# A change to a kernel

A Trainium2 kernel in raw Bass. Each change is traced through the code before it is run; then its result is given, and at the end why.

## The inputs

From the reference program:

~~~python
kernel_name = 'mk_gnn_ffn_d1_gnn_r32_0107b0'
~~~

The reference program's inputs, by name, type and shape:

~~~text
x: float32 [625, 256]
src: int32 [20000]
dst: int32 [20000]
L0_gnn_W0: float32 [512, 256]
L0_gnn_b0: float32 [256]
L0_gnn_W1: float32 [512, 256]
L0_gnn_b1: float32 [256]
L0_gnn_W2: float32 [512, 256]
L0_gnn_b2: float32 [256]
L0_gnn_Wf: float32 [1024, 256]
L0_gnn_bf: float32 [256]
L0_ffn_Wg: float32 [256, 8]
L0_ffn_bg: float32 [8]
L0_ffn_W1: float32 [8, 256, 512]
L0_ffn_b1: float32 [8, 512]
L0_ffn_W2: float32 [8, 512, 256]
L0_ffn_b2: float32 [8, 256]
~~~

## The kernel

This version passes the check below. Parts that the changes do not touch are left out, as marked.

~~~python
import concourse.bass as bass
from concourse import mybir
from contextlib import ExitStack
import numpy as np
NODES = 625
EDGES = 20000
D = 256
LEVELS = 3
EXPERTS = 8
HID = 512
EPS = 1e-5
P = 128
NT = -(-NODES // P)
NPAD = NT * P
LAST = NODES - (NT - 1) * P
KC = D // P
HC = HID // P
EP = 125
ET = EDGES // EP
EH = 2
EQ = ET // EH
assert EP * ET == EDGES and EQ * EH == ET and EQ <= P
CT = 4
CHUNKS = ET // CT
UNROLL = 8
RING = 4
TURNS = CHUNKS // UNROLL
WD = 36
AW = NPAD + WD
MAX_PASSES = -(-NODES // WD)
LOW = 32
BR = LOW + LEVELS + 1
KEY = 1024
assert 2 * CT * EP < 4096
SEGMENTS = [0, 2, 4, TURNS]
SEG_TILES = [[0, 1], [2], [3, 4]]
WARM_DEGREE, WARM_NORM, WARM_GATE, WARM_ROUTE, WARM_GATHER = 10, 12, 4, 10, 24
MAX_TILES = (2 * NODES + EXPERTS * (P - 1)) // P
MIN_PAIRS = -(-2 * NODES // P) // 2
MAX_PAIRS = MAX_TILES // 2
SLOT_TILES = 2 * (MAX_PAIRS + 2)
SPARE = NODES
def build(nc, x, src, dst, W, B, Wf, bf, Wg, bg, W1, b1, W2, b2, out):
    f32, f32r = mybir.dt.float32, mybir.dt.float32r
    bf16, i32, i16, u32 = mybir.dt.bfloat16, mybir.dt.int32, mybir.dt.int16, mybir.dt.uint32
    ALU = mybir.AluOpType
    ACT = mybir.ActivationFunctionType
    AX = mybir.AxisListType
    ds = bass.ds
    ctx = ExitStack()
    with ctx:
        def sb(name, shape, dt, scope=ctx):
            return scope.enter_context(nc.sbuf_tensor(name, shape, dt))
        def sem(name):
            return ctx.enter_context(nc.semaphore(name))
# ... lines 56 to 61 left out
        ident = sb("ident", [P, P], f32)
# ... lines 63 to 67 left out
        std = sb("std", [P, NT], f32)
        rstd = sb("rstd", [P, NT], f32)
        var_eps = sb("var_eps", [P, NT], f32)
        newton = sb("newton", [P, NT], f32)
        iota_lo = sb("iota_lo", [P, P, CT], i16)
        gnn = ExitStack()
        w_stage = sb("w_stage", [P, 3, KC, D], f32, gnn)
        w_hi = sb("w_hi", [P, 2, KC, 3 * D], f32r, gnn)
        w_lo = sb("w_lo", [P, 2, KC, 3 * D], f32r, gnn)
# ... lines 77 to 121 left out
        ffn = ExitStack()
        b1_bc = sb("b1_bc", [P, EXPERTS, HID], f32, ffn)
        b2_bc = sb("b2_bc", [P, EXPERTS, D], f32, ffn)
        xc = sb("xc", [P, NT, D], f32, ffn)
# ... lines 126 to 144 left out
        slot_of = sb("slot_of", [P, 2, NT], f32, ffn)
        slot_i = sb("slot_i", [P, 2, NT], i32, ffn)
        pos_i = sb("pos_i", [P, 2, NT], i32, ffn)
        pos_f = sb("pos_f", [P, 2, NT], f32, ffn)
        slot_1 = sb("slot_1", [P, 2, NT], f32, ffn)
        from_tile = sb("from_tile", [P, 2, SLOT_TILES, NT], f32, ffn)
        in_tile = sb("in_tile", [P, 2, SLOT_TILES, NT], f32, ffn)
        hot_pos = sb("hot_pos", [P, SLOT_TILES, NT], f32, ffn)
        tile_start = sb("tile_start", [P, SLOT_TILES, NT], f32, ffn)
        pair_pos = sb("pair_pos", [P, 2, NT], f32, ffn)
        row_id = sb("row_id", [P, NT], f32, ffn)
        hot_place = sb("hot_place", [P, 2, NT, P], f32r, ffn)
        row_in_tile = sb("row_in_tile", [P, 2, SLOT_TILES, NT], f32r, ffn)
        spare_row = sb("spare_row", [P, 1], f32, ffn)
        unused = sb("unused", [P, SLOT_TILES], f32, ffn)
        row_of = sb("row_of", [P, SLOT_TILES], i32, ffn)
        row_now = sb("row_now", [P, 2], i32, ffn)
        iota_s = sb("iota_s", [P, SLOT_TILES], f32, ffn)
        past = sb("past", [1, SLOT_TILES, EXPERTS], f32, ffn)
        owner = sb("owner", [1, SLOT_TILES + 1], f32, ffn)
        owner_i = sb("owner_i", [1, SLOT_TILES + 1], i32, ffn)
        pairs_i = sb("pairs_i", [1, 2], i32, ffn)
        iota_p = sb("iota_p", [P, P], f32, ffn)
        hot_slot = sb("hot_slot", [P, NT, 2 * P], f32r, ffn)
        xt = sb("xt", [P, KC, 2 * P], f32, ffn)
        h_pre = sb("h_pre", [P, HID], f32, ffn)
        h_act = sb("h_act", [P, HID], f32, ffn)
        h_t = sb("h_t", [P, HC, P], f32, ffn)
        warm = sb("warm", [P, NT], f32, ffn)
        y_sb = sb("y_sb", [P, 2, D], f32, ffn)
        ffn.close()
        bank = [ctx.enter_context(nc.psum_tensor(f"bank{i}", [P, 512], f32)) for i in range(2)]
        cnt_ps = ctx.enter_context(nc.psum_tensor("cnt_ps", [P, 1024], f32))
        bank += [cnt_ps[:, 0:512], cnt_ps[:, 512:1024]]
        bank += [ctx.enter_context(nc.psum_tensor("bank4", [P, 512], f32))]
        g_ps = [ctx.enter_context(nc.psum_tensor(f"g_ps{i}", [P, 512], f32)) for i in range(3)]
        def g_tile(t):
            return g_ps[t // 2][:, (t % 2) * D:(t % 2) * D + D]
# ... lines 183 to 243 left out
        score_ps = sem("score_ps")
        both_ready = sem("both_ready")
        prefix_ps = sem("prefix_ps")
        pair_taken = sem("pair_taken")
        hot_ready = sem("hot_ready")
        gathered = sem("gathered")
        xt_ready = sem("xt_ready")
        up_done = sem("up_done")
        pre_ready = sem("pre_ready")
        act_ready = sem("act_ready")
# ... lines 254 to 258 left out
        row_pairs_ready = sem("row_pairs_ready")
        row_ps = sem("row_ps")
        rows_ready = sem("rows_ready")
        row_taken = sem("row_taken")
        y_scattered = sem("y_scattered")
        y_landed = sem("y_landed")
        all_scattered = sem("all_scattered")
        pool_turn = sem("pool_turn")
        x1_stored = sem("x1_stored")
        block = ctx.enter_context(nc.Block())
        x_rows = x[0:(NT - 1) * P, :].rearrange("(t p) d -> p t d", p=P)
        HALVES = [(0, 3 * P), (3 * P, NPAD)]
        Z_OUT = [(h, c) for h in range(2) for c in range(KC)]
        Z_ORDER = (2, 3, 0, 1)
        def part(i):
            (h, c) = Z_OUT[i]
            return slice(*HALVES[h]), c
        def z_bank(i):
            return bank[i][:, 0:HALVES[Z_OUT[i][0]][1] - HALVES[Z_OUT[i][0]][0]]
        def rdeg_bank(h):
            return (bank[4][:, 0:HALVES[0][1]], g_ps[2][:, D:2 * D])[h]
        YS_ORDER = (3, 4, 0, 1, 2)
        def ys_bank(l, j):
            return bank[(4, 2, 3)[j % 3] if l == 0 else (4, 0, 1)[j % 3]][:, 0:D]
        DVE_ADDS = [(u, slice(0, NPAD)) for u in range(NT - 2)] + [(NT - 2, slice(0, NPAD // 2))]
        POOL_ADDS = [(NT - 1, slice(0, NPAD)), (NT - 2, slice(NPAD // 2, NPAD))]
        def gather_ps():
            return bank[0].rearrange("p (k s) -> p k s", k=KC)
        def pairs(eng):
            return eng.value_load(pairs_i[0:1, 0:1], min_val=MIN_PAIRS, max_val=MAX_PAIRS)
        def odd_tile(eng):
            return eng.value_load(pairs_i[0:1, 1:2], min_val=0, max_val=1)
        def expert_of(eng, s):
            return eng.value_load(owner_i[0:1, ds(s, 1)], min_val=0, max_val=EXPERTS - 1)
        def pane(c):
            return bank[c % 2][:, 0:NT * WD].rearrange("p (n w) -> p n w", n=NT)
        def pass_end(eng):
            return eng.value_load(meta_i[0:1, 0:1], min_val=2, max_val=MAX_PASSES + 1)
        def general(eng):
            return eng.value_load(meta_i[0:1, 1:2], min_val=0, max_val=1)
        def window_start(eng, c):
            return eng.value_load(base_i[0:1, ds(c, 1)], min_val=0, max_val=NPAD)
        @block.sync
        def _(sp):
            sp.dma_start(dst_nat[:], dst.rearrange("(j q e) -> q j e", j=EH, e=EP)).then_inc(edges_in, 16)
            sp.dma_start(src_nat[:], src.rearrange("(j q e) -> q j e", j=EH, e=EP)).then_inc(edges_in, 16)
            sp.dma_start(dst_chunk[:], dst.rearrange("(c e) -> c e", c=CHUNKS)).then_inc(chunks_in, 16)
            sp.wait_ge(x_zeroed, 1)
            sp.dma_start(x_sb[:, 0:NT - 1, :], x_rows).then_inc(x_in, 16)
            sp.dma_start(x_sb[0:LAST, NT - 1, :], x[(NT - 1) * P:NODES, :]).then_inc(x_in, 16)
            sp.wait_ge(b_zeroed, 1)
            for i, b in enumerate(B + [bf]):
                for row in (i, LOW + i):
                    sp.dma_start(b_rows[row:row + 1, :], b.unsqueeze(0)).then_inc(small_in, 16)
            for l in range(LEVELS + 1):
                if l:
                    sp.wait_ge(w_split, l)
                if l < LEVELS:
                    sp.dma_start(w_stage[:, 0:2, :, :],
                                 W[l].rearrange("(h k p) d -> p h k d", h=2, k=KC)).then_inc(w_in[l], 16)
                sp.dma_start(w_stage[:, 2, :, :],
                             Wf[l * D:(l + 1) * D, :].rearrange("(k p) d -> p k d", k=KC)).then_inc(w_in[l], 16)
            sp.dma_start(wg_sb[:], Wg.rearrange("(k p) e -> p k e", k=KC)).then_inc(ffn_w_in, 16)
            sp.dma_start(bg_bc[:], bg.partition_broadcast(P)).then_inc(ffn_w_in, 16)
            for e in range(EXPERTS):
                sp.dma_start(w1_sb[:, e, :, :], W1[e].rearrange("(k p) h -> p k h", k=KC)).then_inc(ffn_w_in, 16)
                sp.dma_start(w2_sb[:, e, :, :], W2[e].rearrange("(k p) d -> p k d", k=HC)).then_inc(ffn_w_in, 16)
            sp.wait_ge(x1_ready, NT)
            sp.dma_start(out[0:(NT - 1) * P, :].rearrange("(t p) d -> p t d", p=P), x1_sb[:, 0:NT - 1, :])\
                .then_inc(x1_stored, 16)
            sp.dma_start(out[(NT - 1) * P:NODES, :], x1_sb[0:LAST, NT - 1, :]).then_inc(x1_stored, 16)
            sp.dma_start(out[SPARE:, :], x1_sb[:, 0, :]).then_inc(x1_stored, 16)
            for e in range(EXPERTS):
                sp.dma_start(b1_bc[:, e, :], b1[e].partition_broadcast(P)).then_inc(ffn_b_in, 16)
            sp.dma_start(b2_bc[:], b2.rearrange("e d -> (e d)").partition_broadcast(P)
                         .rearrange("p (e d) -> p e d", e=EXPERTS)).then_inc(ffn_b_in, 16)
            sp.wait_ge(all_scattered, 1)
        @block.gpsimd
        def _(pool):
            n = [0]
            def chain(ins):
                n[0] += 1
                ins.then_inc(pool_chain, 1)
                pool.wait_ge(pool_chain, n[0])
# ... lines 343 to 362 left out
            pool.tensor_tensor(row_pick[:], ident[0:BR, 0:LEVELS + 1].unsqueeze(2).broadcast_to((BR, LEVELS + 1, P)),
                               ident[0:BR, LOW:LOW + LEVELS + 1].unsqueeze(2).broadcast_to((BR, LEVELS + 1, P)),
                               ALU.add).then_inc(b_ready, 1)
            pool.wait_ge(small_in, 16 * 2 * (LEVELS + 1))
            chain(pool.tensor_copy(b_split[:], b_rows[:]))
# ... lines 368 to 370 left out
            for l in range(LEVELS):
                pool.tensor_tensor(b_level[:, l, :], b_split[:].bitcast(f32),
                                   row_pick[:, l, 0:1].bitcast(f32).broadcast_to((BR, D)), ALU.mult).then_inc(b_ready, 1)
                pool.wait_ge(b_ready, 3 + l)
            def split_weights(l):
                r = l % 2
                pool.wait_ge(w_in[l], 32 if l < LEVELS else 16)
                if l >= 2:
                    pool.wait_ge(z_done if l - 2 < LEVELS else g_done, 4 * (l - 1))
                parts = [(2, w_stage[:, 2, :, :])]
                if l < LEVELS:
                    chain(pool.tensor_tensor(w_stage[:, 0, :, :], w_stage[:, 0, :, :], w_stage[:, 1, :, :], ALU.subtract))
                    parts = [(0, w_stage[:, 1, :, :]), (1, w_stage[:, 0, :, :]), (2, w_stage[:, 2, :, :])]
                for i, part in parts:
                    pool.tensor_copy(w_hi[:, r, :, i * D:(i + 1) * D], part).then_inc(pool_chain, 1)
                    n[0] += 1
                pool.wait_ge(pool_chain, n[0])
                for i, part in parts:
                    pool.tensor_tensor(w_lo[:, r, :, i * D:(i + 1) * D], part,
                                       w_hi[:, r, :, i * D:(i + 1) * D].bitcast(f32), ALU.subtract)\
                        .then_inc(pool_chain, 1)
                    n[0] += 1
                pool.wait_ge(pool_chain, n[0])
                pool.sem_inc(w_split, 1)
# ... lines 395 to 397 left out
            for i, (u, cols) in enumerate(POOL_ADDS):
                pool.tensor_tensor(a_hi[:, u, cols], a_hi[:, u, cols].bitcast(f32), a_f[:, u, cols], ALU.add)\
                    .then_inc(a_added_pool, 1)
                pool.wait_ge(a_added_pool, i + 1)
            for l in range(2, LEVELS + 1):
                split_weights(l)
            pool.wait_ge(x1_ready, NT)
            pool.iota(iota_e[:], pattern=[[0, NT], [1, EXPERTS]], base=0, channel_multiplier=0,
                      allow_small_or_imprecise_dtypes=True).then_inc(ffn_consts, 1)
            pool.iota(node_id[:], pattern=[[P, NT]], base=0, channel_multiplier=1,
                      allow_small_or_imprecise_dtypes=True).then_inc(ffn_consts, 1)
            pool.memset(zeros_e[:], 0.0).then_inc(ffn_consts, 1)
            pool.iota(row_id[:], pattern=[[P, NT]], base=1, channel_multiplier=1,
                      allow_small_or_imprecise_dtypes=True).then_inc(ffn_consts, 1)
            pool.iota(iota_s[:], pattern=[[1, SLOT_TILES]], base=0, channel_multiplier=0,
                      allow_small_or_imprecise_dtypes=True).then_inc(ffn_consts, 1)
            pool.iota(iota_p[:], pattern=[[1, P]], base=1, channel_multiplier=0,
                      allow_small_or_imprecise_dtypes=True).then_inc(ffn_consts, 1)
            pool.iota(tile_start[:], pattern=[[P, SLOT_TILES], [0, NT]], base=0, channel_multiplier=0,
                      allow_small_or_imprecise_dtypes=True).then_inc(ffn_consts, 1)
            pool.iota(spare_row[:], pattern=[[0, 1]], base=SPARE + 1, channel_multiplier=1,
                      allow_small_or_imprecise_dtypes=True).then_inc(ffn_consts, 1)
            pool.sem_inc(y_landed, 2)
            pool.wait_ge(x1_stored, 48)
            pool.wait_ge(rows_ready, 1)
            n_pairs = pairs(pool)
            is_odd = odd_tile(pool)
            pool.tensor_copy(row_now[:], row_of[:, 0:2]).then_inc(row_taken, 1)
            pool.wait_ge(row_taken, 1)
            def scatter(s, h):
                pool.wait_ge(y_ready, s + 2)
                pool.sem_inc(pool_turn, 1)
                pool.indirect_dma_start(
                    out=out, out_offset=bass.IndirectOffsetOnAxis(ap=row_now[:, h:h + 1], axis=0),
                    in_=y_sb[:, h, :], in_offset=None, compute_op=ALU.add).then_inc(y_scattered, 16)
                pool.wait_ge(y_scattered, s * 16 + 16)
                pool.sem_inc(y_landed, 1)
            with pool.Fori(0, n_pairs) as p:
                for h in range(2):
                    scatter(p * 2 + h, h)
                pool.tensor_copy(row_now[:], row_of[:, ds(p * 2 + 2, 2)]).then_inc(row_taken, 1)
                pool.wait_ge(row_taken, p + 2)
            with pool.If(is_odd > 0):
                scatter(n_pairs * 2, 0)
            pool.sem_inc(all_scattered, 1)
        @block.scalar
        def _(act):
            act.wait_ge(var_ready, 1)
            act.activation(std[:], var_eps[:], ACT.Sqrt).then_inc(std_ready, 1)
            for i, (h, c) in enumerate(Z_OUT):
                act.wait_ge(xn_t_done, i + 1)
                a, b = HALVES[h]
                act.copy(ht_f[:, c, a:b], bank[i][:, 0:b - a]).then_inc(h0_copied, 1)
                act.copy(ht_hi[:, c, a:b], bank[i][:, 0:b - a]).then_inc(ht_hi_done, 1)
            def ys_upper(l, j):
                t = j if l == 0 else YS_ORDER[j]
                act.wait_ge(ys_done, l * NT + j + 1)
                if l == 0:
                    act.copy(ys_hi[:, t, :], ys_bank(l, j)).then_inc(ys_hi_done, 1)
                else:
                    act.activation(ys_hi[:, t, :], ys_bank(l, j), ACT.Copy, scale=rdeg_col[:, t:t + 1])\
                        .then_inc(ys_hi_done, 1)
            def write_turn(matrices, turn, g, summed, first):
                for c in range(UNROLL):
                    start = window_start(act, g * UNROLL + c)
                    act.wait_ge(a_written, turn * UNROLL + (c + 2))
                    act.wait_ge(summed, first + (c + 1))
                    act.copy(matrices[c % 2][:, :, ds(start, WD)], pane(c)).then_inc(a_written, 1)
            act.wait_ge(a_zeroed, 2)
            act.wait_ge(base_ready, 1)
# ... lines 468 to 484 left out
            act.wait_ge(cnt_read, 1)
            act.copy(cnt_r[:], cnt_f[0:BR, :]).then_inc(cnt_read, 1)
            for i in Z_ORDER:
                cols, c = part(i)
                act.wait_ge(u0_ready, c + 1)
                act.copy(ut_hi[:, c, cols], ht_f[:, c, cols]).then_inc(ut_hi_done, 1)
            for l in range(LEVELS):
                for j, i in enumerate(Z_ORDER):
# ... lines 493 to 505 left out
                for j, i in enumerate(Z_ORDER):
                    cols, c = part(i)
                    act.wait_ge(ht_f_done, 4 * l + j + 1)
                    act.copy(to[:, c, cols], ht_f[:, c, cols]).then_inc(ht_hi_done, 1)
            act.wait_ge(var_ready, 2)
            act.activation(std[:], var_eps[:], ACT.Sqrt).then_inc(std_ready, 1)
            for i in range(NT):
                act.wait_ge(xc_t_ps, i + 1)
                act.copy(xc_t[:, :, i * P:(i + 1) * P],
                         bank[i % 2][:, 0:D].rearrange("p (k s) -> p k s", k=KC)).then_inc(xc_t_ready, 1)
            act.wait_ge(rstd_ready, 2)
            for t in range(NT):
                act.activation(x2_hi[:, t, :], xc[:, t, :], ACT.Copy, scale=rstd[:, t:t + 1]).then_inc(x2_hi_done, 1)
            act.activation(warm[:], std[:], ACT.Gelu)
            def gathered_x(p):
                act.wait_ge(gathered, p + 1)
                act.copy(xt[:], gather_ps()).then_inc(xt_ready, 1)
            def gelu(s):
                act.wait_ge(pre_ready, s + 1)
                act.activation(h_act[:], h_pre[:], ACT.Gelu).then_inc(act_ready, 1)
            def h_transposed(s):
                act.wait_ge(t_done, s + 1)
                act.copy(h_t[:], bank[2].rearrange("p (k s) -> p k s", k=HC)).then_inc(h_t_ready, 1)
            gathered_x(0)
            gelu(0)
            act.wait_ge(experts_ready, 2)
            n_pairs = pairs(act)
            with act.Fori(0, n_pairs) as p:
                h_transposed(p * 2)
                act.wait_ge(up_done, p * 2 + 2)
                gathered_x(p + 1)
                gelu(p * 2 + 1)
                h_transposed(p * 2 + 1)
                gelu(p * 2 + 2)
            with act.If(odd_tile(act) > 0):
                h_transposed(n_pairs * 2)
        @block.vector
        def _(dve):
            n = [0]
            def mark(ins):
                n[0] += 1
                ins.then_inc(vec, 1)
            def wait_marked():
                dve.wait_ge(vec, n[0])
            def chain(ins):
                mark(ins)
                wait_marked()
            def reciprocal_std(round_):
                dve.wait_ge(std_ready, round_)
                chain(dve.reciprocal(rstd[:], std[:]))
                chain(dve.tensor_tensor(newton[:], rstd[:], rstd[:], ALU.mult))
                chain(dve.tensor_tensor(newton[:], newton[:], var_eps[:], ALU.mult))
                chain(dve.tensor_scalar(newton[:], newton[:], -0.5, 1.5, ALU.mult, ALU.add))
                dve.tensor_tensor(rstd[:], rstd[:], newton[:], ALU.mult).then_inc(rstd_ready, 1)
                dve.wait_ge(rstd_ready, round_)
            dve.wait_ge(edges_in, 32)
# ... lines 562 to 581 left out
            def set_windows():
                dve.tensor_tensor(edge_rel[:, 1, :].rearrange("p (c i) -> p c i", i=CT),
                                  edge_key[:].rearrange("p (c i) -> p c i", i=CT),
                                  span_bc[0:EP, 0, :].unsqueeze(2).broadcast_to((EP, CHUNKS, CT)), ALU.subtract)
                dve.tensor_copy(base_i[:], span_bc[0:1, 0, :]).then_inc(base_ready, 1)
# ... lines 587 to 593 left out
            chain(last)
            dve.tensor_scalar(var_eps[:], mv[:, :, 1], EPS, None, ALU.add).then_inc(var_ready, 1)
            reciprocal_std(1)
            for t in range(NT):
                dve.tensor_scalar(xn[:, t, :], x_sb[:, t, :], mv[:, t, 0:1], rstd[:, t:t + 1],
                                  ALU.subtract, ALU.mult).then_inc(xn_ready, 1)
            def ys_lower(l, j):
                t = j if l == 0 else YS_ORDER[j]
                dve.wait_ge(ys_hi_done, l * NT + j + 1)
                if l == 0:
                    dve.tensor_tensor(ys_lo[:, t, :], ys_bank(l, j), ys_hi[:, t, :].bitcast(f32),
                                      ALU.subtract).then_inc(ys_ready, 1)
                else:
                    dve.scalar_tensor_tensor(ys_lo[:, t, :], ys_bank(l, j), rdeg_col[:, t:t + 1],
                                             ys_hi[:, t, :].bitcast(f32), ALU.mult, ALU.subtract)\
                        .then_inc(ys_ready, 1)
# ... lines 610 to 649 left out
            with dve.If(general(dve) > 0):
                with dve.Fori(1, pass_end(dve)) as v:
# ... lines 652 to 661 left out
                    dve.tensor_scalar(span_bc[:, 0, :], span_bc[:, 0, :], float(WD), float(NPAD),
                                      ALU.add, ALU.min).then_inc(window_moved, 1)
                    dve.wait_ge(window_moved, v)
            dve.wait_ge(a_complete, 1)
# ... lines 666 to 670 left out
            dve.wait_ge(cnt_done, 1)
            dve.tensor_copy(cnt_f[:], cnt_ps[:, 0:NPAD]).then_inc(cnt_read, 1)
            dve.wait_ge(cnt_read, 1)
            dve.wait_ge(h0_copied, 4)
            for c in range(KC):
                dve.tensor_tensor(ht_f[:, c, :], ht_f[:, c, :], cnt_f[:], ALU.mult).then_inc(u0_ready, 1)
            for j, i in enumerate(Z_ORDER):
                cols, c = part(i)
# ... lines 679 to 687 left out
            dve.tensor_tensor(diag[:], rdeg_col[:].unsqueeze(2).broadcast_to((P, NT, P)),
                              ident[:].unsqueeze(1).broadcast_to((P, NT, P)), ALU.mult).then_inc(rdeg_ready, 1)
            for l in range(LEVELS):
                if l == 0:
# ... lines 692 to 694 left out
                for j, i in enumerate(Z_ORDER):
# ... lines 696 to 707 left out
                    dve.scalar_tensor_tensor(ht_f[:, c, cols], z_bank(i), 0.0, rdeg[:, cols],
                                             ALU.max, ALU.mult).then_inc(ht_f_done, 1)
                if l < LEVELS - 1:
                    for j in range(NT):
# ... lines 712 to 718 left out
            G_ORDER = (4, 0, 1, 2, 3)
            for t in G_ORDER:
                same_bank = [u for u in range(NT) if u // 2 == t // 2]
                dve.wait_ge(g_done, max(YS_ORDER.index(u) + 1 for u in same_bank))
                dve.tensor_tensor(x1_sb[:, t, :], g_tile(t), x_sb[:, t, :], ALU.add).then_inc(x1_ready, 1)
                n_x1 = G_ORDER.index(t) + 1
                if n_x1 in (1, 3, NT):
# ... lines 726 to 731 left out
            chain(last)
            dve.tensor_scalar(var_eps[:], mv[:, :, 1], EPS, None, ALU.add).then_inc(var_ready, 1)
            for t in range(NT):
                dve.tensor_scalar(xc[:, t, :], x1_sb[:, t, :], mv[:, t, 0:1], None, ALU.subtract).then_inc(xc_ready, 1)
            reciprocal_std(2)
            dve.wait_ge(xc_ready, NT)
# ... lines 738 to 741 left out
            for t in range(NT):
                dve.wait_ge(x2_hi_done, t + 1)
                dve.scalar_tensor_tensor(x2_lo[:, t, :], xc[:, t, :], rstd[:, t:t + 1], x2_hi[:, t, :].bitcast(f32),
                                         ALU.mult, ALU.subtract).then_inc(x2_lo_done, 1)
            dve.wait_ge(score_ps, 1)
            tokens = (P, NT, EXPERTS)
# ... lines 748 to 794 left out
            wait_marked()
            mark(dve.scalar_tensor_tensor(in_tile[:], from_tile[:], float(P), from_tile[:], ALU.is_le, ALU.mult))
            dve.tensor_copy(owner_i[:], owner[:])
            wait_marked()
            mark(dve.tensor_tensor(hot_pos[:], in_tile[:, 0], in_tile[:, 1], ALU.max))
            dve.tensor_scalar(pos_f[:], pos_i[:], 1.0, None, ALU.add)
            wait_marked()
            def take_pair(p):
                dve.tensor_copy(pair_pos[:], hot_pos[:, ds(p * 2, 2), :]).then_inc(pair_taken, 1)
            def one_hot(p, place):
                for h in range(2):
                    last = dve.tensor_tensor(hot_slot[:, :, h * P:(h + 1) * P],
                                             iota_p[:].unsqueeze(1).broadcast_to((P, NT, P)),
                                             place[:, h, :].unsqueeze(2).broadcast_to((P, NT, P)), ALU.is_equal)
                last.then_inc(hot_ready, 1)
                dve.wait_ge(hot_ready, p + 1)
            def add_b1(s, e):
                dve.wait_ge(up_done, s + 1)
                dve.wait_ge(act_ready, s)
                dve.tensor_tensor(h_pre[:], bank[1][:, :], b1_bc[:, ds(e, 1), :], ALU.add).then_inc(pre_ready, 1)
            def add_b2(s, h, e):
                dve.wait_ge(y_landed, s + 1)
                dve.wait_ge(down_done, s + 1)
                dve.tensor_tensor(y_sb[:, h, :], bank[3][:, 0:D], b2_bc[:, ds(e, 1), :], ALU.add).then_inc(y_ready, 1)
            one_hot(0, hot_pos[:, 0:2, :])
            dve.tensor_single_scalar(pairs_i[:, 0:1], owner_i[:, SLOT_TILES:], 1, ALU.arith_shift_right)\
                .then_inc(experts_ready, 1)
            dve.tensor_single_scalar(pairs_i[:, 1:2], owner_i[:, SLOT_TILES:], 1, ALU.bitwise_and)\
                .then_inc(experts_ready, 1)
            dve.tensor_tensor(hot_place[:].rearrange("p k t m -> p (k t) m"),
                              iota_p[:].unsqueeze(1).broadcast_to((P, 2 * NT, P)),
                              pos_f[:].rearrange("p k t -> p (k t)").unsqueeze(2).broadcast_to((P, 2 * NT, P)),
                              ALU.is_equal)
            def row_of_tile(k):
                return dve.scalar_tensor_tensor(row_in_tile[:, k], in_tile[:, k], 0.0,
                                                row_id[:].unsqueeze(1).broadcast_to((P, SLOT_TILES, NT)),
                                                ALU.is_gt, ALU.mult)
            row_of_tile(0)
            row_of_tile(1).then_inc(row_pairs_ready, 1)
            dve.wait_ge(gathered, 1)
            one_hot(1, hot_pos[:, 2:4, :])
            dve.wait_ge(experts_ready, 2)
            dve.wait_ge(ffn_b_in, 16 * (EXPERTS + 1))
            e = expert_of(dve, 0)
            dve.wait_ge(up_done, 1)
            dve.tensor_tensor(h_pre[:], bank[1][:, :], b1_bc[:, ds(e, 1), :], ALU.add).then_inc(pre_ready, 1)
            dve.wait_ge(row_ps, 1)
            rows_1 = bank[4][:, 0:SLOT_TILES]
            chain(dve.tensor_scalar(unused[:], rows_1, 0.0, spare_row[:], ALU.is_equal, ALU.mult))
            dve.scalar_tensor_tensor(row_of[:], rows_1, -1.0, unused[:], ALU.add, ALU.add).then_inc(rows_ready, 1)
            dve.sem_inc(y_ready, 1)
            n_pairs = pairs(dve)
            with dve.Fori(0, n_pairs) as p:
                a, b = p * 2, p * 2 + 1
                e_b = expert_of(dve, b)
                e_a = expert_of(dve, a)
                add_b1(b, e_b)
                take_pair(p + 2)
                dve.wait_ge(gathered, p + 2)
                dve.wait_ge(pair_taken, p + 1)
                one_hot(p + 2, pair_pos)
                add_b2(a, 0, e_a)
                add_b1(b + 1, expert_of(dve, b + 1))
                add_b2(b, 1, e_b)
            with dve.If(odd_tile(dve) > 0):
                s = n_pairs * 2
                add_b2(s, 0, expert_of(dve, s))
        @block.tensor
        def _(pe):
            def exact3(out_, lhs, rhs, first, last):
                (lh, ll), (rh, rl) = lhs, rhs
                pe.matmul(out_, lh, rh, start=first, stop=False, skip_group_check=True)
                pe.matmul(out_, lh, rl, start=False, stop=False, skip_group_check=True)
                return pe.matmul(out_, ll, rh, start=False, stop=last, skip_group_check=True)
            def keep_busy(n, free=3):
                for _ in range(n):
                    pe.matmul(bank[free][:, 0:P], ident[:], ident[:], start=True, stop=True)
# ... lines 872 to 893 left out
            def ys_product(l, j):
                t = j if l == 0 else YS_ORDER[j]
                r, cols, o = l % 2, slice(t * P, (t + 1) * P), ys_bank(l, j)
                (hi, lo) = (ht_hi, ht_lo) if l == 0 else (ut_hi, ut_lo)
                for k in range(KC):
                    last = exact3(o, (hi[:, k, cols], lo[:, k, cols]),
                                  (w_hi[:, r, k, 0:D], w_lo[:, r, k, 0:D]), k == 0, k == KC - 1)
                last.then_inc(ys_done, 1)
            def g_product(l, t, hi=ht_hi, lo=ht_lo):
                r, cols = l % 2, slice(t * P, (t + 1) * P)
                for k in range(KC):
                    last = exact3(g_tile(t), (hi[:, k, cols], lo[:, k, cols]),
                                  (w_hi[:, r, k, 2 * D:], w_lo[:, r, k, 2 * D:]), False,
                                  l == LEVELS and k == KC - 1)
                return last
            pe.wait_ge(b_ready, 2)
            for t in range(NT):
                pe.matmul(g_tile(t), row_pick[:, LEVELS, :], b_split[:], start=t % 2 == 0, stop=False,
                          skip_group_check=True)
            def sum_turn(turn, g, add_to=None):
                for c in range(UNROLL):
                    if add_to is not None:
# ... lines 916 to 956 left out
            def degrees(ones, a_t):
                for u in range(NT):
                    pe.wait_ge(a_added, min(u + 1, NT - 1))
                    if u >= NT - 2:
                        pe.wait_ge(a_added_pool, 2)
                    for cols in parts:
                        last = pe.matmul(cnt_ps[:, cols], ones, a_t[:, u, cols], start=u == 0, stop=u == NT - 1,
                                         skip_group_check=True)
                last.then_inc(cnt_done, 1)
# ... lines 966 to 969 left out
            def gathered_sum(l, i, y_parts, a_t, first, last):
                cols, c = part(i)
                m = slice(c * P, (c + 1) * P)
                for u in range(NT):
                    for y in y_parts:
                        step = pe.matmul(z_bank(i), y[:, u, m], a_t[:, u, cols],
                                         start=first and u == 0 and y is y_parts[0],
                                         stop=last and u == NT - 1 and y is y_parts[-1], skip_group_check=True)
                if last:
                    step.then_inc(z_done, 1)
            def own_part(l, i, bias, cnt, first, last):
                cols, c = part(i)
                m = slice(c * P, (c + 1) * P)
                pe.matmul(z_bank(i), bias[:, l, m], cnt[:, cols], start=first, stop=False, skip_group_check=True)
                for k in range(KC):
                    step = exact3(z_bank(i), (w_hi[:, l % 2, k, D + c * P:D + (c + 1) * P],
                                              w_lo[:, l % 2, k, D + c * P:D + (c + 1) * P]),
                                  (ut_hi[:, k, cols], ut_lo[:, k, cols]), False, last and k == KC - 1)
                if last and c == KC - 1:
                    step.then_inc(z_done, KC)
            def add_h(l):
                pe.wait_ge(ht_ready, 4 * (l + 1))
                for t in range(NT):
                    step = g_product(l, t)
                step.then_inc(g_added, 1)
# ... lines 995 to 1076 left out
                last = pe.matmul(total, ones_bf[:], both_bf[:, t, :], start=False, stop=t == NT - 1,
                                 skip_group_check=True)
            last.then_inc(prefix_ps, 1)
            def gather(p):
                pe.wait_ge(hot_ready, p + 1)
                for k in range(KC):
                    o = bank[0][:, k * 2 * P:(k + 1) * 2 * P]
                    for t in range(NT):
                        pe.matmul(o, x2_hi[:, t, k * P:(k + 1) * P], hot_slot[:, t, :], start=t == 0 and k == 0,
                                  stop=False, skip_group_check=True)
                        last = pe.matmul(o, x2_lo[:, t, k * P:(k + 1) * P], hot_slot[:, t, :], start=False,
                                         stop=t == NT - 1, skip_group_check=True)
                last.then_inc(gathered, 1)
            def up(h, e):
                for k in range(KC):
                    last = pe.matmul(bank[1][:, :], xt[:, k, h * P:(h + 1) * P], w1_sb[:, ds(e, 1), k, :],
                                     start=k == 0, stop=k == KC - 1)
                last.then_inc(up_done, 1)
            def transpose_h(s):
                pe.wait_ge(act_ready, s + 1)
                for k in range(HC):
                    last = pe.transpose(bank[2][:, k * P:(k + 1) * P], h_act[:, k * P:(k + 1) * P], ident[:])
                last.then_inc(t_done, 1)
            def down(s, e):
                pe.wait_ge(y_ready, s + 1)
                pe.wait_ge(h_t_ready, s + 1)
                for k in range(HC):
                    last = pe.matmul(bank[3][:, 0:D], h_t[:, k, :], w2_sb[:, ds(e, 1), k, :], start=k == 0,
                                     stop=k == HC - 1)
                last.then_inc(down_done, 1)
            keep_busy(WARM_GATHER)
            pe.wait_ge(x2_lo_done, NT)
            gather(0)
            pe.wait_ge(row_pairs_ready, 1)
            for k in range(2):
                for t in range(NT):
                    last = pe.matmul(bank[4][:, 0:SLOT_TILES], hot_place[:, k, t, :], row_in_tile[:, k, :, t],
                                     start=k == 0 and t == 0, stop=k == 1 and t == NT - 1)
            last.then_inc(row_ps, 1)
            pe.wait_ge(experts_ready, 2)
            e = expert_of(pe, 0)
            pe.wait_ge(xt_ready, 1)
            up(0, e)
            n_pairs = pairs(pe)
            with pe.Fori(0, n_pairs) as p:
                a, b = p * 2, p * 2 + 1
                gather(p + 1)
                e_a = expert_of(pe, a)
                transpose_h(a)
                e_b = expert_of(pe, b)
                up(1, e_b)
                e_next = expert_of(pe, b + 1)
                down(a, e_a)
                transpose_h(b)
                pe.wait_ge(xt_ready, p + 2)
                up(0, e_next)
                down(b, e_b)
            with pe.If(odd_tile(pe) > 0):
                s = n_pairs * 2
                transpose_h(s)
                down(s, expert_of(pe, s))
_INS = ["x", "src", "dst"] + [f"L0_gnn_{n}" for n in ("W0", "b0", "W1", "b1", "W2", "b2", "Wf", "bf")] \
    + [f"L0_ffn_{n}" for n in ("Wg", "bg", "W1", "b1", "W2", "b2")]
def kernel(**inputs):
    import concourse.bacc as bacc
    from concourse.bass_utils import run_bass_kernel_spmd
    nc = bacc.Bacc("TRN2", target_bir_lowering=False, num_devices=1)
    arrays, ap = {}, {}
    for name in _INS:
        a = np.ascontiguousarray(inputs[name])
        arrays[f"in_{name}"] = a
        ap[name] = nc.dram_tensor(f"in_{name}", a.shape, mybir.dt.from_np(a.dtype), kind="ExternalInput").ap()
    out = nc.dram_tensor("out_rows", (SPARE + P, D), mybir.dt.float32, kind="ExternalOutput").ap()
# ... lines 1150 to 1156 left out
~~~

## The check

Each version is built for the chip and then run in the instruction-level simulator with its race detector on. The run must end, and the outputs must be finite and agree with the reference within bounds. A version can fail by a data race, a semaphore race, a deadlock, NaN or inf, wrong values, a read of memory that it has not written, or a refusal by the build. The simulator fills memory that was never written with NaN and refuses most reads of bytes that still belong to an earlier tile.

## Change 1, to the kernel above

~~~diff
--- before.py
+++ after.py
@@ -40,6 +40,8 @@
 MAX_PAIRS = MAX_TILES // 2
 SLOT_TILES = 2 * (MAX_PAIRS + 2)
 SPARE = NODES
+SCRATCH = NPAD + P
+assert SPARE + P <= SCRATCH
 def build(nc, x, src, dst, W, B, Wf, bf, Wg, bg, W1, b1, W2, b2, out):
     f32, f32r = mybir.dt.float32, mybir.dt.float32r
     bf16, i32, i16, u32 = mybir.dt.bfloat16, mybir.dt.int32, mybir.dt.int16, mybir.dt.uint32
@@ -70,6 +72,8 @@
         var_eps = sb("var_eps", [P, NT], f32)
         newton = sb("newton", [P, NT], f32)
         iota_lo = sb("iota_lo", [P, P, CT], i16)
+        x2_rows = nc.dram_tensor("x2_rows", (SCRATCH, D), f32, kind="Internal").ap()
+        y_odd = nc.dram_tensor("y_odd", (SCRATCH, D), f32, kind="Internal").ap()
         gnn = ExitStack()
         w_stage = sb("w_stage", [P, 3, KC, D], f32, gnn)
         w_hi = sb("w_hi", [P, 2, KC, 3 * D], f32r, gnn)
@@ -151,14 +155,12 @@
         in_tile = sb("in_tile", [P, 2, SLOT_TILES, NT], f32, ffn)
         hot_pos = sb("hot_pos", [P, SLOT_TILES, NT], f32, ffn)
         tile_start = sb("tile_start", [P, SLOT_TILES, NT], f32, ffn)
-        pair_pos = sb("pair_pos", [P, 2, NT], f32, ffn)
         row_id = sb("row_id", [P, NT], f32, ffn)
         hot_place = sb("hot_place", [P, 2, NT, P], f32r, ffn)
         row_in_tile = sb("row_in_tile", [P, 2, SLOT_TILES, NT], f32r, ffn)
         spare_row = sb("spare_row", [P, 1], f32, ffn)
         unused = sb("unused", [P, SLOT_TILES], f32, ffn)
         row_of = sb("row_of", [P, SLOT_TILES], i32, ffn)
-        row_now = sb("row_now", [P, 2], i32, ffn)
         iota_s = sb("iota_s", [P, SLOT_TILES], f32, ffn)
         past = sb("past", [1, SLOT_TILES, EXPERTS], f32, ffn)
         owner = sb("owner", [1, SLOT_TILES + 1], f32, ffn)
@@ -166,6 +168,10 @@
         pairs_i = sb("pairs_i", [1, 2], i32, ffn)
         iota_p = sb("iota_p", [P, P], f32, ffn)
         hot_slot = sb("hot_slot", [P, NT, 2 * P], f32r, ffn)
+        x2_f = sb("x2_f", [P, NT, D], f32, ffn)
+        xg = sb("xg", [P, 2, D], f32, ffn)
+        row_put = sb("row_put", [P, 2], i32, ffn)
+        row_get = sb("row_get", [P, 2], i32, ffn)
         xt = sb("xt", [P, KC, 2 * P], f32, ffn)
         h_pre = sb("h_pre", [P, HID], f32, ffn)
         h_act = sb("h_act", [P, HID], f32, ffn)
@@ -244,9 +250,18 @@
         score_ps = sem("score_ps")
         both_ready = sem("both_ready")
         prefix_ps = sem("prefix_ps")
-        pair_taken = sem("pair_taken")
         hot_ready = sem("hot_ready")
         gathered = sem("gathered")
+        odd_zeroed = sem("odd_zeroed")
+        zeros_ready = sem("zeros_ready")
+        x2_f_done = sem("x2_f_done")
+        x2_stored = sem("x2_stored")
+        get_taken = sem("get_taken")
+        put_taken = sem("put_taken")
+        x_gathered = [sem(f"x_gathered{h}") for h in range(2)]
+        x_t_done = sem("x_t_done")
+        scattered = [sem(f"scattered{h}") for h in range(2)]
+        odd_added = sem("odd_added")
         xt_ready = sem("xt_ready")
         up_done = sem("up_done")
         pre_ready = sem("pre_ready")
@@ -259,11 +274,7 @@
         row_pairs_ready = sem("row_pairs_ready")
         row_ps = sem("row_ps")
         rows_ready = sem("rows_ready")
-        row_taken = sem("row_taken")
-        y_scattered = sem("y_scattered")
-        y_landed = sem("y_landed")
         all_scattered = sem("all_scattered")
-        pool_turn = sem("pool_turn")
         x1_stored = sem("x1_stored")
         block = ctx.enter_context(nc.Block())
         x_rows = x[0:(NT - 1) * P, :].rearrange("(t p) d -> p t d", p=P)
@@ -328,6 +339,9 @@
                 .then_inc(x1_stored, 16)
             sp.dma_start(out[(NT - 1) * P:NODES, :], x1_sb[0:LAST, NT - 1, :]).then_inc(x1_stored, 16)
             sp.dma_start(out[SPARE:, :], x1_sb[:, 0, :]).then_inc(x1_stored, 16)
+            sp.wait_ge(zeros_ready, 1)
+            sp.dma_start(y_odd.rearrange("(p r) d -> p r d", p=P),
+                         xg[:, 0:1, :].broadcast_to((P, SCRATCH // P, D))).then_inc(odd_zeroed, 16)
             for e in range(EXPERTS):
                 sp.dma_start(b1_bc[:, e, :], b1[e].partition_broadcast(P)).then_inc(ffn_b_in, 16)
             sp.dma_start(b2_bc[:], b2.rearrange("e d -> (e d)").partition_broadcast(P)
@@ -402,6 +416,7 @@
             for l in range(2, LEVELS + 1):
                 split_weights(l)
             pool.wait_ge(x1_ready, NT)
+            pool.memset(xg[:], 0.0).then_inc(zeros_ready, 1)
             pool.iota(iota_e[:], pattern=[[0, NT], [1, EXPERTS]], base=0, channel_multiplier=0,
                       allow_small_or_imprecise_dtypes=True).then_inc(ffn_consts, 1)
             pool.iota(node_id[:], pattern=[[P, NT]], base=0, channel_multiplier=1,
@@ -417,28 +432,52 @@
                       allow_small_or_imprecise_dtypes=True).then_inc(ffn_consts, 1)
             pool.iota(spare_row[:], pattern=[[0, 1]], base=SPARE + 1, channel_multiplier=1,
                       allow_small_or_imprecise_dtypes=True).then_inc(ffn_consts, 1)
-            pool.sem_inc(y_landed, 2)
+            pool.wait_ge(rows_ready, 1)
+            pool.tensor_copy(row_get[:], row_of[:, 2:4]).then_inc(get_taken, 1)
+            pool.wait_ge(x2_stored, 32)
+            pool.wait_ge(odd_zeroed, 16)
+            pool.wait_ge(get_taken, 1)
+            def gather(h):
+                pool.indirect_dma_start(
+                    out=xg[:, h, :], out_offset=None, in_=x2_rows,
+                    in_offset=bass.IndirectOffsetOnAxis(ap=row_get[:, h:h + 1], axis=0)).then_inc(x_gathered[h], 16)
+            for h in range(2):
+                gather(h)
             pool.wait_ge(x1_stored, 48)
-            pool.wait_ge(rows_ready, 1)
+            for h in range(2):
+                pool.sem_inc(scattered[h], 16)
             n_pairs = pairs(pool)
             is_odd = odd_tile(pool)
-            pool.tensor_copy(row_now[:], row_of[:, 0:2]).then_inc(row_taken, 1)
-            pool.wait_ge(row_taken, 1)
-            def scatter(s, h):
+            def scatter(p, h):
+                s = p * 2 + h
+                pool.wait_ge(scattered[h], p * 16 + 16)
+                pool.tensor_copy(row_put[:, h:h + 1], row_of[:, ds(s, 1)]).then_inc(put_taken, 1)
+                pool.wait_ge(put_taken, s + 1)
                 pool.wait_ge(y_ready, s + 2)
-                pool.sem_inc(pool_turn, 1)
                 pool.indirect_dma_start(
-                    out=out, out_offset=bass.IndirectOffsetOnAxis(ap=row_now[:, h:h + 1], axis=0),
-                    in_=y_sb[:, h, :], in_offset=None, compute_op=ALU.add).then_inc(y_scattered, 16)
-                pool.wait_ge(y_scattered, s * 16 + 16)
-                pool.sem_inc(y_landed, 1)
+                    out=(out, y_odd)[h], out_offset=bass.IndirectOffsetOnAxis(ap=row_put[:, h:h + 1], axis=0),
+                    in_=y_sb[:, h, :], in_offset=None, compute_op=ALU.add).then_inc(scattered[h], 16)
             with pool.Fori(0, n_pairs) as p:
+                scatter(p, 0)
                 for h in range(2):
-                    scatter(p * 2 + h, h)
-                pool.tensor_copy(row_now[:], row_of[:, ds(p * 2 + 2, 2)]).then_inc(row_taken, 1)
-                pool.wait_ge(row_taken, p + 2)
+                    pool.wait_ge(x_gathered[h], p * 16 + 16)
+                pool.tensor_copy(row_get[:], row_of[:, ds(p * 2 + 4, 2)]).then_inc(get_taken, 1)
+                pool.wait_ge(get_taken, p + 2)
+                pool.wait_ge(x_t_done, p * 2 + 1)
+                gather(0)
+                scatter(p, 1)
+                pool.wait_ge(x_t_done, p * 2 + 2)
+                gather(1)
             with pool.If(is_odd > 0):
-                scatter(n_pairs * 2, 0)
+                scatter(n_pairs, 0)
+                pool.wait_ge(scattered[0], n_pairs * 16 + 32)
+            pool.wait_ge(scattered[0], n_pairs * 16 + 16)
+            pool.wait_ge(scattered[1], n_pairs * 16 + 16)
+            for h in range(2):
+                pool.wait_ge(x_gathered[h], n_pairs * 16 + 16)
+            pool.dma_start(out[0:NPAD, :], y_odd[0:NPAD, :], accum_op=ALU.add, max_dma_last_dim=4096)\
+                .then_inc(odd_added, 16)
+            pool.wait_ge(odd_added, 16)
             pool.sem_inc(all_scattered, 1)
         @block.scalar
         def _(act):
@@ -516,27 +555,33 @@
             act.wait_ge(rstd_ready, 2)
             for t in range(NT):
                 act.activation(x2_hi[:, t, :], xc[:, t, :], ACT.Copy, scale=rstd[:, t:t + 1]).then_inc(x2_hi_done, 1)
+            for t in range(NT):
+                act.activation(x2_f[:, t, :], xc[:, t, :], ACT.Copy, scale=rstd[:, t:t + 1]).then_inc(x2_f_done, 1)
+            act.wait_ge(x2_f_done, NT)
+            act.dma_start(x2_rows[0:NPAD, :].rearrange("(t p) d -> p t d", p=P), x2_f[:]).then_inc(x2_stored, 16)
+            act.dma_start(x2_rows[NPAD:, :], x2_f[:, 0, :]).then_inc(x2_stored, 16)
             act.activation(warm[:], std[:], ACT.Gelu)
-            def gathered_x(p):
-                act.wait_ge(gathered, p + 1)
-                act.copy(xt[:], gather_ps()).then_inc(xt_ready, 1)
+            def x_transposed(s, h):
+                act.wait_ge(x_t_done, s - 1)
+                act.copy(xt[:, :, h * P:(h + 1) * P], bank[0][:, 0:D].rearrange("p (k s) -> p k s", k=KC))\
+                    .then_inc(xt_ready, 1)
             def gelu(s):
                 act.wait_ge(pre_ready, s + 1)
                 act.activation(h_act[:], h_pre[:], ACT.Gelu).then_inc(act_ready, 1)
             def h_transposed(s):
                 act.wait_ge(t_done, s + 1)
                 act.copy(h_t[:], bank[2].rearrange("p (k s) -> p k s", k=HC)).then_inc(h_t_ready, 1)
-            gathered_x(0)
+            act.wait_ge(gathered, 1)
+            act.copy(xt[:], gather_ps()).then_inc(xt_ready, 2)
             gelu(0)
             act.wait_ge(experts_ready, 2)
             n_pairs = pairs(act)
             with act.Fori(0, n_pairs) as p:
-                h_transposed(p * 2)
-                act.wait_ge(up_done, p * 2 + 2)
-                gathered_x(p + 1)
-                gelu(p * 2 + 1)
-                h_transposed(p * 2 + 1)
-                gelu(p * 2 + 2)
+                for h in range(2):
+                    s = p * 2 + h
+                    h_transposed(s)
+                    x_transposed(s + 2, h)
+                    gelu(s + 1)
             with act.If(odd_tile(act) > 0):
                 h_transposed(n_pairs * 2)
         @block.vector
@@ -799,24 +844,20 @@
             mark(dve.tensor_tensor(hot_pos[:], in_tile[:, 0], in_tile[:, 1], ALU.max))
             dve.tensor_scalar(pos_f[:], pos_i[:], 1.0, None, ALU.add)
             wait_marked()
-            def take_pair(p):
-                dve.tensor_copy(pair_pos[:], hot_pos[:, ds(p * 2, 2), :]).then_inc(pair_taken, 1)
-            def one_hot(p, place):
+            def one_hot(place):
                 for h in range(2):
                     last = dve.tensor_tensor(hot_slot[:, :, h * P:(h + 1) * P],
                                              iota_p[:].unsqueeze(1).broadcast_to((P, NT, P)),
                                              place[:, h, :].unsqueeze(2).broadcast_to((P, NT, P)), ALU.is_equal)
                 last.then_inc(hot_ready, 1)
-                dve.wait_ge(hot_ready, p + 1)
             def add_b1(s, e):
                 dve.wait_ge(up_done, s + 1)
                 dve.wait_ge(act_ready, s)
                 dve.tensor_tensor(h_pre[:], bank[1][:, :], b1_bc[:, ds(e, 1), :], ALU.add).then_inc(pre_ready, 1)
             def add_b2(s, h, e):
-                dve.wait_ge(y_landed, s + 1)
                 dve.wait_ge(down_done, s + 1)
                 dve.tensor_tensor(y_sb[:, h, :], bank[3][:, 0:D], b2_bc[:, ds(e, 1), :], ALU.add).then_inc(y_ready, 1)
-            one_hot(0, hot_pos[:, 0:2, :])
+            one_hot(hot_pos[:, 0:2, :])
             dve.tensor_single_scalar(pairs_i[:, 0:1], owner_i[:, SLOT_TILES:], 1, ALU.arith_shift_right)\
                 .then_inc(experts_ready, 1)
             dve.tensor_single_scalar(pairs_i[:, 1:2], owner_i[:, SLOT_TILES:], 1, ALU.bitwise_and)\
@@ -831,17 +872,15 @@
                                                 ALU.is_gt, ALU.mult)
             row_of_tile(0)
             row_of_tile(1).then_inc(row_pairs_ready, 1)
-            dve.wait_ge(gathered, 1)
-            one_hot(1, hot_pos[:, 2:4, :])
+            dve.wait_ge(row_ps, 1)
+            rows_1 = bank[4][:, 0:SLOT_TILES]
+            chain(dve.tensor_scalar(unused[:], rows_1, 0.0, spare_row[:], ALU.is_equal, ALU.mult))
+            dve.scalar_tensor_tensor(row_of[:], rows_1, -1.0, unused[:], ALU.add, ALU.add).then_inc(rows_ready, 1)
             dve.wait_ge(experts_ready, 2)
             dve.wait_ge(ffn_b_in, 16 * (EXPERTS + 1))
             e = expert_of(dve, 0)
             dve.wait_ge(up_done, 1)
             dve.tensor_tensor(h_pre[:], bank[1][:, :], b1_bc[:, ds(e, 1), :], ALU.add).then_inc(pre_ready, 1)
-            dve.wait_ge(row_ps, 1)
-            rows_1 = bank[4][:, 0:SLOT_TILES]
-            chain(dve.tensor_scalar(unused[:], rows_1, 0.0, spare_row[:], ALU.is_equal, ALU.mult))
-            dve.scalar_tensor_tensor(row_of[:], rows_1, -1.0, unused[:], ALU.add, ALU.add).then_inc(rows_ready, 1)
             dve.sem_inc(y_ready, 1)
             n_pairs = pairs(dve)
             with dve.Fori(0, n_pairs) as p:
@@ -849,15 +888,14 @@
                 e_b = expert_of(dve, b)
                 e_a = expert_of(dve, a)
                 add_b1(b, e_b)
-                take_pair(p + 2)
-                dve.wait_ge(gathered, p + 2)
-                dve.wait_ge(pair_taken, p + 1)
-                one_hot(p + 2, pair_pos)
+                dve.wait_ge(scattered[0], p * 16 + 16)
                 add_b2(a, 0, e_a)
                 add_b1(b + 1, expert_of(dve, b + 1))
+                dve.wait_ge(scattered[1], p * 16 + 16)
                 add_b2(b, 1, e_b)
             with dve.If(odd_tile(dve) > 0):
                 s = n_pairs * 2
+                dve.wait_ge(scattered[0], n_pairs * 16 + 16)
                 add_b2(s, 0, expert_of(dve, s))
         @block.tensor
         def _(pe):
@@ -1077,8 +1115,8 @@
                 last = pe.matmul(total, ones_bf[:], both_bf[:, t, :], start=False, stop=t == NT - 1,
                                  skip_group_check=True)
             last.then_inc(prefix_ps, 1)
-            def gather(p):
-                pe.wait_ge(hot_ready, p + 1)
+            def gather():
+                pe.wait_ge(hot_ready, 1)
                 for k in range(KC):
                     o = bank[0][:, k * 2 * P:(k + 1) * 2 * P]
                     for t in range(NT):
@@ -1092,6 +1130,11 @@
                     last = pe.matmul(bank[1][:, :], xt[:, k, h * P:(h + 1) * P], w1_sb[:, ds(e, 1), k, :],
                                      start=k == 0, stop=k == KC - 1)
                 last.then_inc(up_done, 1)
+            def transpose_x(p, h):
+                pe.wait_ge(x_gathered[h], p * 16 + 16)
+                for k in range(KC):
+                    last = pe.transpose(bank[0][:, k * P:(k + 1) * P], xg[:, h, k * P:(k + 1) * P], ident[:])
+                last.then_inc(x_t_done, 1)
             def transpose_h(s):
                 pe.wait_ge(act_ready, s + 1)
                 for k in range(HC):
@@ -1106,7 +1149,7 @@
                 last.then_inc(down_done, 1)
             keep_busy(WARM_GATHER)
             pe.wait_ge(x2_lo_done, NT)
-            gather(0)
+            gather()
             pe.wait_ge(row_pairs_ready, 1)
             for k in range(2):
                 for t in range(NT):
@@ -1120,16 +1163,18 @@
             n_pairs = pairs(pe)
             with pe.Fori(0, n_pairs) as p:
                 a, b = p * 2, p * 2 + 1
-                gather(p + 1)
                 e_a = expert_of(pe, a)
+                e_b = expert_of(pe, b)
                 transpose_h(a)
-                e_b = expert_of(pe, b)
+                pe.wait_ge(xt_ready, b + 1)
                 up(1, e_b)
+                transpose_x(p, 0)
                 e_next = expert_of(pe, b + 1)
                 down(a, e_a)
                 transpose_h(b)
-                pe.wait_ge(xt_ready, p + 2)
+                pe.wait_ge(xt_ready, b + 2)
                 up(0, e_next)
+                transpose_x(p, 1)
                 down(b, e_b)
             with pe.If(odd_tile(pe) > 0):
                 s = n_pairs * 2
~~~

### Trace

1. Hunks in order.
- Constants: SCRATCH = 640 + 128 = 768, with an assert that 625 + 128 fits.
- DRAM tensors x2_rows and y_odd, both (768, 256).
- SBUF: pair_pos and row_now go; x2_f (5120 B), xg (2048 B), row_put and row_get come.
- Semaphores: pair_taken, row_taken, y_scattered, y_landed, pool_turn go; odd_zeroed, zeros_ready, x2_f_done, x2_stored, get_taken, put_taken, x_gathered[2], x_t_done, scattered[2], odd_added come.
- SP: zeroes y_odd from xg.
- Pool: xg memset, indirect gathers into xg, scatters to out or y_odd by h, a final accumulating DMA.
- ACT: writes x2_f, stores x2_rows, copies xt by halves from bank 0.
- DVE: one_hot runs once and loses `dve.wait_ge(hot_ready, p + 1)`; take_pair goes; the row_of block moves ahead of the first add_b1; add_b2 waits move to scattered.
- PE: the one-hot gather runs once; transpose_x fills bank 0 inside the loop.

2. Index bounds. MAX_TILES = (1250 + 8*127)//128 = 17, MAX_PAIRS = 8, SLOT_TILES = 20. `row_of[:, ds(p * 2 + 4, 2)]` at p = 7 names 18 and 19, inside. An empty slot gets row SPARE + partition, 625 to 752. This is below 768 in both scratch tensors and below the 753 rows of out.

3. Are all scratch rows written before use? x2_rows rows 0 to 639 come from x2_f and rows 640 to 767 from `x2_f[:, 0, :]`. Both add to x2_stored, and Pool waits for 32. y_odd views as 128 x 6 rows and is zeroed whole; `pool.wait_ge(odd_zeroed, 16)` precedes every scatter. The same wait orders the gather into xg behind the memset and behind the zeroing DMA's read. x2_f reads rstd after rstd_ready 2, which follows all xc writes on DVE, and its stores wait x2_f_done NT.

4. Reuse of the earlier stack's bytes. The xg memset follows `pool.wait_ge(x1_ready, NT)`, reached through g_done for all tiles; x2_f starts later still. The layout total cannot be formed, since most allocations are left out. The net growth is about 7 KiB per partition.

5. Gather and transpose loop. At p = 0, transpose_x(0,0) waits x_gathered[0] >= 16, met by the initial gather. Pool issues the next gather(0) only after x_t_done 1, so xg half 0 has been read. At p = 3, PE waits 64, and that gather was issued in trip 2 after x_t_done 5. Half 1 follows x_t_done 2p + 2. row_get is rewritten only after both x_gathered counts reach 16p + 16, so no DMA still reads offsets. The last extra gathers are awaited at n_pairs*16 + 16.

6. Bank 0 and xt. The first copy raises xt_ready to 2. PE's `pe.wait_ge(xt_ready, b + 1)` is 2 at p = 0 and 4 at p = 1, so the previous half-1 copy is finished before transpose_x(p,0). `b + 2` is 3 at p = 0, so the half-0 copy is finished before transpose_x(p,1). xt half 1 is overwritten after x_t_done 2p + 2, behind up(1); half 0 after 2p + 1, behind the earlier up(0). The Trainium skill states that matmuls complete in program order. Each half closes.

7. Could the loop deadlock? Pool's scatter(p,0) needs y_ready 2p + 2, from add_b2(a), from down(a), behind transpose_x(p,0). That needs only a gather issued in trip p - 1. scatter(p,1) needs down(b), behind transpose_x(p,1), whose gather is also already issued. DVE's `scattered[0] >= 16p + 16` counts the sem_inc and p earlier scatters. No cycle appears. The sem_inc of 16 precedes all DMA increments on Pool, so no DMA increment can stand in for it.

8. Scatter buffers. row_put[h] is rewritten after scattered[h] reaches 16p + 16, and y_sb[h] likewise. Even tiles go to out and odd tiles to y_odd, each serial on its own semaphore. The final accumulate waits for both counts, including n*16 + 32 in the odd case. Accumulation issues from GpSimd, which is legal.

9. Moved row_of block. row_ps comes from PE after gather() and the row matmuls, which need hot_ready 1 and row_pairs_ready 1. Both are raised by DVE earlier, so nothing circular results. `unused` is chained before row_of reads it.

10. What did the removed `dve.wait_ge(hot_ready, p + 1)` cover? Before it stand `mark(dve.tensor_tensor(hot_pos[:], ...))`, then `dve.tensor_scalar(pos_f[:], pos_i[:], 1.0, None, ALU.add)` with no increment, then wait_marked(). The mark belongs to hot_pos, issued before pos_f, so that wait does not prove pos_f written. In the old order one_hot(0, ...) followed, and its hot_ready wait, on a later DVE instruction, covered pos_f.

11. Does another wait take its place? After the change come two hot_slot writes, two pairs_i writes carrying experts_ready, and then hot_place, which reads `pos_f[:].rearrange("p k t -> p (k t)")`. DVE performs no wait among them: `dve.wait_ge(experts_ready, 2)` and `dve.wait_ge(row_ps, 1)` both come after hot_place. The read of pos_f therefore has no semaphore between it and its writer.

12. Is same-engine issue order enough? The Trainium skill says that the drain does not make a same-engine read after write safe, and that a semaphore is needed in the vendor's compiler. It also measured that one intervening DVE op removes the staleness on silicon. Here four ops intervene, so correct values are likely. A detector that goes by semaphore order would still report the pair. The kernel chains its other visible DVE read-after-write pairs, such as pair_taken before one_hot, cnt_read and xc_ready.

13. Other readers near the removed wait. owner_i precedes the hot_pos mark, so pairs_i is covered. in_tile was marked and awaited. hot_slot is read by PE through hot_ready 1. Only pos_f is exposed.

14. Weighing. The gather, scatter and transpose protocols close, and the SBUF total remains open. The unordered pos_f write and hot_place read is present on every schedule and comes before the new loop. The forecast is a reported data race on pos_f. The doubt is whether the detector accepts DVE order across the four intervening instructions.

Verdict before the run: it fails with a data race (chance of passing: 27 in 100).

### Result

The version failed with a data race.

~~~text
RaceCondition: Single-core race (core 0)
READ(pos_f) without proper synchronization with prior op WRITE(pos_f) which is DVE instruction #227, but this READ is only synchronized with DVE instructions through #226.
Prior Instruction I-1822 : DVE TensorScalarPtr out=[dt.float32@pos_f_set:[[10, 128], [1, 10]]] in=[dt.int32@pos_i_set:[[10, 128], [1, 10]], 1] op0=AluOpType.add reverse0=False op1=AluOpType.bypass reverse1=False apply_transpose=False is_tensor_scalar_addr=False is_scalar_tensor_tensor=False is_tensor_tensor_scan=False negate_second_output=False 
Current Instruction I-1828 : DVE TensorTensor out=[dt.float32r@hot_place_set:[[1280, 128], [1, 1280]]] in=[dt.float32@iota_p_set:[[128, 128], [0, 10], [1, 128]], dt.float32@pos_f_set:[[10, 128], [1, 10], [0, 128]]] op=AluOpType.is_equal 
~~~

## Trying a fix

Steps 10 and 11 found this fault: `pos_f` is written by DVE #227 (I-1822), while `hot_place` (I-1828) reads it synchronized only through #226, the last instruction covered. Marking the `pos_f` write makes the existing `wait_marked()` cover it, without restoring the removed `hot_ready` wait.

~~~diff
--- before.py
+++ after.py
@@ -843,5 +843,5 @@
             wait_marked()
             mark(dve.tensor_tensor(hot_pos[:], in_tile[:, 0], in_tile[:, 1], ALU.max))
-            dve.tensor_scalar(pos_f[:], pos_i[:], 1.0, None, ALU.add)
+            mark(dve.tensor_scalar(pos_f[:], pos_i[:], 1.0, None, ALU.add))
             wait_marked()
             def one_hot(place):
~~~

The `vec` count now includes the `pos_f` write before `hot_place`, and `n[0]` rises with it, so later `chain` waits stay matched. The patch adds no memory. The loop's gather, transpose and scatter counts close when recounted, but they had not all been exercised when the first race stopped the run. A hidden race in those transfers, or in left-out lines, is the main doubt. Chance of passing: 82 in 100.

The patched version stopped with an error in the simulator.

~~~text
RuntimeError: Attempt to update semaphore #178 scattered0 in software dma but it must start at 0 and instead its value is 16
~~~

### A second try, on top of the first

The first fault is gone: the `pos_f` race is no longer reported, and a second fault that it hid now shows. Change 1 makes Pool run `pool.sem_inc(scattered[h], 16)` before any scatter; the first software DMA then finds `scattered0` (#178) at 16, where it must start at 0. The Trainium skill's page "DMA: Bandwidth & Descriptors" gives the same rule. The old kernel kept its DMA count in `y_scattered` and its seed in `y_landed`. A repair has to leave both `scattered` semaphores to DMAs alone. Before trip p exactly p scatters of that half have been issued, so the waits become p * 16; the odd tail and final waits also drop by 16. `scattered[1]` carries the same slip. The other printed Pool DMA semaphores, both `x_gathered` and `odd_added`, have no seed.

~~~diff
--- before.py
+++ after.py
@@ -445,11 +445,9 @@
                 gather(h)
             pool.wait_ge(x1_stored, 48)
-            for h in range(2):
-                pool.sem_inc(scattered[h], 16)
             n_pairs = pairs(pool)
             is_odd = odd_tile(pool)
             def scatter(p, h):
                 s = p * 2 + h
-                pool.wait_ge(scattered[h], p * 16 + 16)
+                pool.wait_ge(scattered[h], p * 16)
                 pool.tensor_copy(row_put[:, h:h + 1], row_of[:, ds(s, 1)]).then_inc(put_taken, 1)
                 pool.wait_ge(put_taken, s + 1)
@@ -471,7 +469,7 @@
             with pool.If(is_odd > 0):
                 scatter(n_pairs, 0)
-                pool.wait_ge(scattered[0], n_pairs * 16 + 32)
-            pool.wait_ge(scattered[0], n_pairs * 16 + 16)
-            pool.wait_ge(scattered[1], n_pairs * 16 + 16)
+                pool.wait_ge(scattered[0], n_pairs * 16 + 16)
+            pool.wait_ge(scattered[0], n_pairs * 16)
+            pool.wait_ge(scattered[1], n_pairs * 16)
             for h in range(2):
                 pool.wait_ge(x_gathered[h], n_pairs * 16 + 16)
@@ -889,12 +887,12 @@
                 e_a = expert_of(dve, a)
                 add_b1(b, e_b)
-                dve.wait_ge(scattered[0], p * 16 + 16)
+                dve.wait_ge(scattered[0], p * 16)
                 add_b2(a, 0, e_a)
                 add_b1(b + 1, expert_of(dve, b + 1))
-                dve.wait_ge(scattered[1], p * 16 + 16)
+                dve.wait_ge(scattered[1], p * 16)
                 add_b2(b, 1, e_b)
             with dve.If(odd_tile(dve) > 0):
                 s = n_pairs * 2
-                dve.wait_ge(scattered[0], n_pairs * 16 + 16)
+                dve.wait_ge(scattered[0], n_pairs * 16)
                 add_b2(s, 0, expert_of(dve, s))
         @block.tensor
~~~

Every `scattered` threshold falls by the removed 16, so each wait still covers the same DMAs. At p = 0 the waits ask for 0 and pass; each scatter follows the `y_ready` increment of its own `add_b2`, so its increments come after the DVE wait. The remaining risks are a register-held wait for 0 and a fault in the scatters or final accumulation, which the stopped run had not reached. Chance of passing: 82 in 100.

The patched version passed the check.

The run confirms that both patches together let the kernel end with right outputs; the patched version was not run on a chip. Both faults are cured by real order and by DMA-only `scattered` semaphores, and no part of the change is lost. The marked `pos_f` write also holds back `one_hot`, which does not read it. The register-held wait for 0 was accepted.

## Why change 1 failed

The first rule comes from the first message: a DVE read needs a semaphore wait or an explicit drain that proves the earlier DVE write finished. Before the change, `dve.wait_ge(hot_ready, p + 1)` in `one_hot` protected these lines, since its increment sat on a later DVE write. On a chip, by the measurements that step 12 cites, the drain does not make such a read safe, yet one intervening DVE op removed the staleness. Four intervene here, so likely only the checker objects; that is not run.

The second rule comes from the second message and the page named in the second try: a software DMA's semaphore must be 0 at its first DMA use. Before the change the seed and the DMA count lay on two semaphores, and the change merged them.

The trace in hindsight. The forecast was right, by the reported cause. Step 10 decided it by noting that the awaited mark "belongs to hot_pos, issued before pos_f"; step 11 showed that no wait takes the lost one's place.

The result settles step 14's doubt: the checker does not accept DVE order across those four ops. Step 4's open space total is closed too, since the program was built and simulated as far as the race.

The tries correct one reading. Step 7 weighed the `sem_inc` of 16 only for its order before the DMA increments and missed that it may not be there at all, so step 14's "protocols close" did not hold for the scatters as written. With the seed gone and the thresholds lowered, the patched version passed, which bears out the loop order of steps 5 to 8 in this check.

To carry over. When a change removes a wait from a helper, list every earlier unmarked write on the same engine which that wait also covered, and find the wait that now orders each one's next reader. When it merges semaphores or moves a seed, check that each one counting software DMAs is still 0 at its first DMA.
